# Order of the shared-expert chunk splits on the Scalar engine in the first batch, relative to the routed-expert splits

A Trainium2 kernel in raw Bass, reviewed for correctness before it was run.

## The reference

~~~python
import numpy as np
import jax
import jax.numpy as jnp
def _softmax(x, axis=-1):
    return jax.nn.softmax(x, axis=axis)
def _gelu(x):
    return jax.nn.gelu(x, approximate=True)
def _silu(x):
    return jax.nn.silu(x)
def _sigmoid(x):
    return jax.nn.sigmoid(x)
def _layernorm(x, axis=-1, eps=1e-05):
    m = jnp.mean(x, axis=axis, keepdims=True)
    v = jnp.var(x, axis=axis, keepdims=True)
    return (x - m) / jnp.sqrt(v + eps)
def _scatter_add(tgt, idx, src, axis=0):
    return tgt.at[idx].add(src)
def _segment_sum(src, seg, n):
    return jax.ops.segment_sum(src, seg, n)
kernel_name = 'mk_cond_resid_d2_seqx_r4_bbf4a2'
def setup_inputs(seed: int=0):
    np.random.seed(seed)
    _w = jnp.asarray
    def _rec_inputs():
        import jax
        import jax.numpy as jnp
        _rk = jax.random.key(seed)
        x = 7.22e-05 + 1 * jax.random.normal(jax.random.fold_in(_rk, 1), (4, 512, 256), jnp.float32)
        _lenS = 512 - jax.random.randint(jax.random.fold_in(_rk, 7), (4,), 0, max(1, 512 // 4) + 1, jnp.int32)
        _lenS2 = 512 - jax.random.randint(jax.random.fold_in(_rk, 8), (4,), 0, max(1, 512 // 4) + 1, jnp.int32)
        cond_8 = jax.random.uniform(jax.random.fold_in(_rk, 11), (4, 8), jnp.float32, 0.0, 0.999837)
        return (x, cond_8)
    x, cond_8 = _rec_inputs()
    def _L0_cond_setup():
        import jax, jax.numpy as jnp
        import numpy as np
        key = jax.random.key(seed)
        k1, k2, k3, k4, k5 = jax.random.split(key, 5)
        B, N, T, O, G = (32, 64, 256, 256, 8)
        x = jax.random.normal(k1, (B, N, T), dtype=jnp.float32)
        y = jax.random.uniform(k2, (B, G), dtype=jnp.float32)
        weight = jax.random.normal(k3, (G, O, T), dtype=jnp.float32) * (1.0 / np.sqrt(T))
        mask = jax.random.uniform(k4, (O, T), dtype=jnp.float32)
        bias = jax.random.normal(k5, (O,), dtype=jnp.float32)
        return {'x': x, 'y': y, 'weight': weight, 'mask': mask, 'bias': bias}
    _L0_cond_all = _L0_cond_setup()
    _L0_cond_in = {k: v for k, v in _L0_cond_all.items() if k in ('weight', 'mask', 'bias')}
    del _L0_cond_all
    def _L1_cond_setup():
        import jax, jax.numpy as jnp
        import numpy as np
        TOP_K = 2
        NUM_MOE_LAYERS = 12
        def _gemma_mlp(x, gate_w, up_w, down_w):
            g = jnp.einsum('bsh,hi->bsi', x, gate_w)
            u = jnp.einsum('bsh,hi->bsi', x, up_w)
            return jnp.einsum('bsi,ih->bsh', jax.nn.gelu(g, approximate=True) * u, down_w)
        key = jax.random.key(seed)
        ks = jax.random.split(key, 8)
        B, S, H, I, E = (32, 64, 256, 1024, 8)
        std = 0.02
        return {'x': jax.random.normal(ks[0], (B, S, H), jnp.float32), 'router_logits': jax.random.normal(ks[1], (B, E), jnp.float32), 'skill_gate': jax.random.normal(ks[2], (E, H, I), jnp.float32) * std, 'skill_up': jax.random.normal(ks[3], (E, H, I), jnp.float32) * std, 'skill_down': jax.random.normal(ks[4], (E, I, H), jnp.float32) * std, 'shared_gate': jax.random.normal(ks[5], (H, I), jnp.float32) * std, 'shared_up': jax.random.normal(ks[6], (H, I), jnp.float32) * std, 'shared_down': jax.random.normal(ks[7], (I, H), jnp.float32) * std}
    _L1_cond_all = _L1_cond_setup()
    _L1_cond_in = {k: v for k, v in _L1_cond_all.items() if k in ('skill_gate', 'skill_up', 'skill_down', 'shared_gate', 'shared_up', 'shared_down')}
    del _L1_cond_all
    return {'x': x, 'cond_8': cond_8, 'L0_cond_weight': _L0_cond_in['weight'], 'L0_cond_mask': _L0_cond_in['mask'], 'L0_cond_bias': _L0_cond_in['bias'], 'L1_cond_skill_gate': _L1_cond_in['skill_gate'], 'L1_cond_skill_up': _L1_cond_in['skill_up'], 'L1_cond_skill_down': _L1_cond_in['skill_down'], 'L1_cond_shared_gate': _L1_cond_in['shared_gate'], 'L1_cond_shared_up': _L1_cond_in['shared_up'], 'L1_cond_shared_down': _L1_cond_in['shared_down']}
def reference(x, cond_8, L0_cond_weight, L0_cond_mask, L0_cond_bias, L1_cond_skill_gate, L1_cond_skill_up, L1_cond_skill_down, L1_cond_shared_gate, L1_cond_shared_up, L1_cond_shared_down):
    import jax
    import jax.numpy as jnp
    def _L0_cond_ref(x, y, weight, mask, bias):
        import jax, jax.numpy as jnp
        import numpy as np
        masked_w = weight * mask[None, :, :]
        w_bot = jnp.einsum('bg,got->bot', y, masked_w)
        return jnp.einsum('bnt,bot->bno', x, w_bot) + bias
    def _L1_cond_ref(x, router_logits, skill_gate, skill_up, skill_down, shared_gate, shared_up, shared_down):
        import jax, jax.numpy as jnp
        import numpy as np
        TOP_K = 2
        NUM_MOE_LAYERS = 12
        def _gemma_mlp(x, gate_w, up_w, down_w):
            g = jnp.einsum('bsh,hi->bsi', x, gate_w)
            u = jnp.einsum('bsh,hi->bsi', x, up_w)
            return jnp.einsum('bsi,ih->bsh', jax.nn.gelu(g, approximate=True) * u, down_w)
        B = x.shape[0]
        E = skill_gate.shape[0]
        rw = jax.nn.softmax(router_logits.astype(jnp.float32), axis=-1)
        w, sel = jax.lax.top_k(rw, TOP_K)
        w = w / w.sum(axis=-1, keepdims=True)
        w = w.astype(x.dtype)
        scale = 1.0 / NUM_MOE_LAYERS
        w = scale * w + (1.0 - scale) * jax.lax.stop_gradient(w)
        dense_w = jnp.zeros((B, E), x.dtype).at[jnp.arange(B)[:, None], sel].add(w)
        def step(acc, params):
            g, u, d, we = params
            return (acc + we[:, None, None] * _gemma_mlp(x, g, u, d), None)
        out, _ = jax.lax.scan(step, jnp.zeros_like(x), (skill_gate, skill_up, skill_down, dense_w.T))
        out = out + _gemma_mlp(x, shared_gate, shared_up, shared_down)
        return out
    x = x + _L0_cond_ref(x, cond_8, L0_cond_weight, L0_cond_mask, L0_cond_bias)
    x = x + _L1_cond_ref(x, cond_8, L1_cond_skill_gate, L1_cond_skill_up, L1_cond_skill_down, L1_cond_shared_gate, L1_cond_shared_up, L1_cond_shared_down)
    return x
_drawn_inputs = setup_inputs
def setup_inputs(seed=0):
    import zlib
    import numpy as np
    out = dict(_drawn_inputs(seed))
    spreads = {}
    factors = {}
    for name, (base, spread) in spreads.items():
        noise = np.random.default_rng([zlib.crc32(name.encode()), seed]).standard_normal(out[name].shape)
        drawn = base * np.exp(spread * noise) if base else spread * noise
        out[name] = jnp.asarray(drawn.astype(out[name].dtype))
    for name, factor in factors.items():
        out[name] = (out[name] * factor).astype(out[name].dtype)
    return out
~~~

## The kernel before

This version failed with a data race:

~~~text
RaceCondition: Single-core race (core 0)
WRITE(sh_hi) without proper synchronization with prior op READ(sh_hi) which is Pool instruction #23, but this WRITE is only synchronized with Pool instructions through #20.
Prior Instruction I-3157 :  PL TensorTensor wait:S[w_hi_done]>=8 out=[dt.float32r@sh_lo_set+5376:[[6144, 128], [1, 768]]] in=[dt.float32@raw_set+5376:[[6144, 128], [1, 768]], dt.float32@sh_hi_set+5376:[[6144, 128], [1, 768]]] op=AluOpType.subtract  update:S[w_lo_done]++1
Current Instruction I-1916 : ACT TensorCopy wait:S[raw_in7]>=16 out=[dt.float32r@sh_hi_set+5376:[[6144, 128], [1, 768]]] in=[dt.float32@raw_set+5376:[[6144, 128], [1, 768]]]  update:S[w_hi_done]++1
~~~

~~~python
from contextlib import ExitStack
import concourse.bass as bass
from concourse import mybir
P = 128
F32 = mybir.dt.float32
F32R = mybir.dt.float32r
U32 = mybir.dt.uint32
ALU = mybir.AluOpType
ACT = mybir.ActivationFunctionType
AX_X = mybir.AxisListType.X
TOP_K = 2
SCALE = 1.0 / 12
LAG = 2
FINAL = 3
FIRST = 3
RAW_SLOTS = 8
RING = 8
H_SLOTS = LAG + 1
SPLIT_LEAD = 4
WARM_UP = 5
L0_STEP = 13
def build(nc, xT, cond, l0_w, l0_mask, experts, shared, outT):
    B, _, HH, T = xT.shape
    G = l0_w.shape[0]
    E, CHUNKS, _, WC = experts.shape
    D = HH * P
    L0C = HH * D
    GATE, UP, DOWN = 0, D, 2 * D
    STEPS = (1 + TOP_K) * CHUNKS
    ECH = TOP_K * CHUNKS
    OUT_PIECES = [(hh, slice(0, T)) for hh in range(HH - 1)] + [(HH - 1, slice(t, t + T // 2)) for t in (0, T // 2)]
    TOPPED = B
    ROUTED_SHIFTED = TOPPED + 1
    assert RAW_SLOTS == CHUNKS == RING and STEPS % 2 == 0 and STEPS % H_SLOTS == 0 and G == E == 8
    with ExitStack() as ctx:
        def sb(name, shape, dt=F32):
            return ctx.enter_context(nc.sbuf_tensor(name, shape, dt))
        def psum(name, shape):
            return ctx.enter_context(nc.psum_tensor(name, shape, F32))
        def sem(name):
            return ctx.enter_context(nc.semaphore(name))
        cond_row = sb("cond_row", [1, B * E])
        ones = sb("ones", [1, P])
        cond_all = sb("cond_all", [P, B, E])
        top = sb("top", [P, B, 8])
        top_idx = sb("top_idx", [P, B, 8], U32)
        shifted = sb("shifted", [P, B, 8])
        exps = sb("exps", [P, B, 8])
        exp_sum = sb("exp_sum", [P, B])
        exp_rsum = sb("exp_rsum", [P, B])
        probs = sb("probs", [P, B, 8])
        pair_sum = sb("pair_sum", [P, B])
        pair_rsum = sb("pair_rsum", [P, B])
        pair = sb("pair", [P, B, TOP_K])
        pair_rest = sb("pair_rest", [P, B, TOP_K])
        route_w = sb("route_w", [P, B * TOP_K])
        cond_cur = sb("cond_cur", [P, G])
        route_cur = sb("route_cur", [P, TOP_K])
        ident = sb("ident", [P, P])
        ident_r = sb("ident_r", [P, P], F32R)
        l0_raw = sb("l0_raw", [P, G, L0C])
        mask = sb("mask", [P, HH, D + 1])
        l0_first = sb("l0_first", [P, L0C])
        l0_hi = sb("l0_hi", [P, L0C], F32R)
        l0_lo = sb("l0_lo", [P, L0C], F32R)
        x_in = sb("x_in", [P, HH, T])
        x_hi = sb("x_hi", [P, HH, T], F32R)
        x_lo = sb("x_lo", [P, HH, T], F32R)
        x1 = sb("x1", [P, 2 * HH * T])
        x1_hi = sb("x1_hi", [P, 2 * HH * T], F32R)
        x1_lo = sb("x1_lo", [P, 2 * HH * T], F32R)
        raw = sb("raw", [P, RAW_SLOTS, WC])
        sh_hi = sb("sh_hi", [P, CHUNKS, WC], F32R)
        sh_lo = sb("sh_lo", [P, CHUNKS, WC], F32R)
        ex_hi = sb("ex_hi", [P, RING, WC], F32R)
        ex_lo = sb("ex_lo", [P, RING, WC], F32R)
        gelu = sb("gelu", [P, 2, T])
        h_hi = sb("h_hi", [P, H_SLOTS, T], F32R)
        h_lo = sb("h_lo", [P, H_SLOTS, T], F32R)
        out_sb = sb("out_sb", [P, HH, T])
        diag = out_sb[:].rearrange("p h t -> p (h t)").rearrange("p (g m) -> p g m", m=P)
        zeros = h_hi[:, H_SLOTS - 1]
        g_ps = psum("g_ps", [P, 2, T])
        u_ps = psum("u_ps", [P, 2, T])
        o_ps = psum("o_ps", [P, HH, T])
        l0_ps = psum("l0_ps", [P, HH, T])
        FINAL_PS = [l0_ps[:, 0], l0_ps[:, 1, 0:T // 2], g_ps[:, 0, 0:T // 2]]
        l0_acc = l0_ps[:, 0]
        mix_ps = u_ps[:, 1, 0:D]
        idle_ps = g_ps[:, 1]
        cond_ps = l0_ps[:, 0, 0:B * E]
        zeroed = sem("zeroed")
        ident_done = sem("ident_done")
        ident_r_done = sem("ident_r_done")
        diag_done = sem("diag_done")
        mixed = sem("mixed")
        cond_in = sem("cond_in")
        cond_spread = sem("cond_spread")
        cond_ready = sem("cond_ready")
        ones_done = sem("ones_done")
        l0_in = [sem(f"l0_in{g}") for g in range(G)]
        mask_in = [sem(f"mask_in{oh}") for oh in range(HH)]
        x_loaded = [sem(f"x_loaded{hh}") for hh in range(HH)]
        raw_in = [sem(f"raw_in{i}") for i in range(RAW_SLOTS)]
        routed = sem("routed")
        indexed = sem("indexed")
        weighed = sem("weighed")
        exp_done = sem("exp_done")
        cond_picked = sem("cond_picked")
        route_picked = sem("route_picked")
        combined = sem("combined")
        masked = sem("masked")
        l0_hi_done = sem("l0_hi_done")
        l0_lo_done = sem("l0_lo_done")
        x_hi_done = sem("x_hi_done")
        x_lo_done = sem("x_lo_done")
        l0_done = sem("l0_done")
        x1_done = sem("x1_done")
        x1_hi_done = sem("x1_hi_done")
        x1_lo_done = sem("x1_lo_done")
        w_hi_done = sem("w_hi_done")
        w_lo_done = sem("w_lo_done")
        part_hi_done = sem("part_hi_done")
        part_lo_done = sem("part_lo_done")
        g_done = sem("g_done")
        u_done = sem("u_done")
        gelu_done = sem("gelu_done")
        h_done = sem("h_done")
        h_hi_done = sem("h_hi_done")
        h_lo_done = sem("h_lo_done")
        down_done = sem("down_done")
        sum0_done = sem("sum0_done")
        out_done = sem("out_done")
        last_out_done = sem("last_out_done")
        rest_done = sem("rest_done")
        final_done = sem("final_done")
        stored = sem("stored")
        def bias_of(oh):
            return mask[:, oh, D:D + 1]
        def x1_at(t, b, hh):
            at = (b % 2) * (HH * T) + hh * T
            return t[:, bass.ds(at, T)]
        block = ctx.enter_context(nc.Block())
        @block.sync
        def _(sp):
            def load_x_half(b, hh):
                sp.dma_start(x_in[:, hh], xT[bass.ds(b, 1), :, hh].rearrange("a p t -> (a p) t")).then_inc(x_loaded[hh], 16)
            def load_x(b):
                if isinstance(b, int) and b == 1:
                    sp.wait_ge(x_hi_done, HH)
                    sp.wait_ge(x_lo_done, HH)
                else:
                    sp.wait_ge(x1_done, HH * b)
                for hh in range(HH):
                    load_x_half(b, hh)
            def load_l0(g):
                sp.dma_start(l0_raw[:, g], l0_w[g]).then_inc(l0_in[g], 16)
            def load_expert(b, j, e):
                sp.wait_ge(w_lo_done, ECH * b + CHUNKS + j - RAW_SLOTS + 1)
                src = experts[bass.ds(e, 1), j % CHUNKS].rearrange("a p w -> (a p) w")
                sp.dma_start(raw[:, j % RAW_SLOTS], src).then_inc(raw_in[j % RAW_SLOTS], 16)
            def expert_of(b, k):
                return sp.value_load(top_idx[0:1, bass.ds(b, 1), k], min_val=0, max_val=E - 1)
            def batch(b, with_next):
                if with_next and not isinstance(b, int):
                    load_x(b + 1)
                e = expert_of(b, 1)
                for j in range(CHUNKS, ECH):
                    load_expert(b, j, e)
                if with_next:
                    e = expert_of(b + 1, 0)
                    for j in range(CHUNKS):
                        load_expert(b + 1, j, e)
                for i, (hh, tokens) in enumerate(OUT_PIECES):
                    if with_next:
                        sp.wait_ge(out_done, len(OUT_PIECES) * b + i + 2)
                    elif i != 1:
                        sp.wait_ge(last_out_done, i + 1)
                    if with_next or i != 1:
                        dst = outT[bass.ds(b, 1), :, hh, tokens].rearrange("a p t -> (a p) t")
                        sp.dma_start(dst, out_sb[:, hh, tokens]).then_inc(stored, 16)
            sp.sem_inc(stored, 1)
            for g in range(2):
                load_l0(g)
            load_x_half(0, 0)
            for g in range(2, 4):
                load_l0(g)
            load_x_half(0, 1)
            for g in range(4, G):
                load_l0(g)
            for oh in range(HH):
                sp.dma_start(mask[:, oh], l0_mask[oh]).then_inc(mask_in[oh], 16)
            for c in range(CHUNKS):
                sp.dma_start(raw[:, c % RAW_SLOTS], shared[c]).then_inc(raw_in[c % RAW_SLOTS], 16)
            load_x(1)
            sp.wait_ge(indexed, B)
            e = expert_of(0, 0)
            for j in range(CHUNKS):
                load_expert(0, j, e)
            batch(0, True)
            with sp.Fori(1, B - 1) as b:
                batch(b, True)
            batch(B - 1, False)
            sp.wait_ge(stored, 16 * len(OUT_PIECES) * B + 1)
        @block.tensor
        def _(pe):
            def mix_l0(g):
                pe.wait_ge(diag_done, g + 1)
                pe.wait_ge(l0_in[g], 16)
                mm = pe.matmul(mix_ps, diag[:, g], l0_raw[:, g, D:2 * D], start=(g == 0), stop=(g == G - 1))
                if g == G - 1:
                    mm.then_inc(mixed, 1)
            def pass_x():
                pe.wait_ge(ident_r_done, 1)
                for hh in range(HH):
                    pe.wait_ge(x_hi_done, hh + 1)
                    pe.matmul(l0_ps[:, hh], ident_r[:], x_hi[:, hh], start=True, stop=False)
                    pe.wait_ge(x_lo_done, hh + 1)
                    pe.matmul(l0_ps[:, hh], ident_r[:], x_lo[:, hh], start=False, stop=False)
            def first_layer_0():
                for oh in range(HH):
                    pe.wait_ge(l0_hi_done, oh + 1)
                    for x in (x_hi, x_lo):
                        for th in range(HH):
                            at = oh * D + th * P
                            pe.matmul(l0_ps[:, oh], l0_hi[:, at:at + P], x[:, th], start=False, stop=False)
                    pe.wait_ge(l0_lo_done, oh + 1)
                    for th in range(HH):
                        at = oh * D + th * P
                        mm = pe.matmul(l0_ps[:, oh], l0_lo[:, at:at + P], x_hi[:, th], start=False, stop=(th == HH - 1))
                    mm.then_inc(l0_done, 1)
            def first_layer(b):
                pe.wait_ge(l0_hi_done, HH * b + HH)
                pe.wait_ge(l0_lo_done, HH * b + HH)
                for oh in range(HH):
                    for th in range(HH):
                        for w in (l0_hi, l0_lo):
                            if oh == 0 and w is l0_hi:
                                pe.wait_ge(x_hi_done, HH * b + th + 1)
                            at = oh * D + th * P
                            pe.matmul(l0_ps[:, oh], w[:, at:at + P], x_hi[:, th], start=(th == 0 and w is l0_hi), stop=False)
                pe.wait_ge(x_lo_done, HH * b + HH)
                for oh in range(HH):
                    for th in range(HH):
                        at = oh * D + th * P
                        mm = pe.matmul(l0_ps[:, oh], l0_hi[:, at:at + P], x_lo[:, th], start=False, stop=(th == HH - 1))
                    mm.then_inc(l0_done, 1)
            def weights(s):
                if s < CHUNKS:
                    return sh_hi[:, s], sh_lo[:, s]
                return ex_hi[:, (s - CHUNKS) % RING], ex_lo[:, (s - CHUNKS) % RING]
            def gate_up(b, s):
                n = STEPS * b + s
                w_hi, w_lo = weights(s)
                by_parts = isinstance(b, int) and b == 0 and s < FIRST
                if by_parts:
                    pass
                elif s < CHUNKS:
                    pe.wait_ge(w_lo_done, s + 1)
                else:
                    pe.wait_ge(w_lo_done, ECH * b + s + 1)
                gate, up = (g_ps[:, s % 2], GATE), (u_ps[:, s % 2], UP)
                for hh in range(HH):
                    if s == 0:
                        pe.wait_ge(x1_hi_done, HH * b + hh + 1)
                    for (ps, off), free in ((gate, gelu_done), (up, h_lo_done)):
                        if hh == 0 and (not isinstance(n, int) or n >= 2):
                            pe.wait_ge(free, n - 1)
                        at = off + hh * P
                        for w in (w_hi, w_lo):
                            if by_parts and hh == 0:
                                pe.wait_ge(part_hi_done if w is w_hi else part_lo_done, 2 * s + (off == UP) + 1)
                            pe.matmul(ps, w[:, at:at + P], x1_at(x1_hi, b, hh), start=(hh == 0 and w is w_hi), stop=False)
                for (ps, off), done in ((gate, g_done), (up, u_done)):
                    for hh in range(HH):
                        if s == 0 and off == GATE:
                            pe.wait_ge(x1_lo_done, HH * b + hh + 1)
                        at = off + hh * P
                        mm = pe.matmul(ps, w_hi[:, at:at + P], x1_at(x1_lo, b, hh), start=False, stop=(hh == HH - 1))
                    mm.then_inc(done, 1)
            def down(b, s):
                n = STEPS * b + s
                w_hi, w_lo = weights(s)
                pe.wait_ge(h_lo_done, n + 1)
                if isinstance(b, int) and b == 0 and s < FIRST:
                    pe.wait_ge(w_lo_done, s + 1)
                if s == 0:
                    pe.wait_ge(out_done, len(OUT_PIECES) * b + 1)
                closes = isinstance(b, int) and b == B - 1 and s == STEPS - FINAL - 1
                for oh in range(HH):
                    at = DOWN + oh * P
                    for i, (w, x) in enumerate(((w_hi, h_hi), (w_hi, h_lo), (w_lo, h_hi))):
                        mm = pe.matmul(o_ps[:, oh], w[:, at:at + P], x[:, s % H_SLOTS], start=(s == 0 and i == 0), stop=((closes or s == STEPS - 1) and i == 2))
                    if s == STEPS - 1 and oh == 0:
                        mm.then_inc(sum0_done, 1)
                mm.then_inc(down_done, 1)
            def final_down(s):
                w_hi, w_lo = weights(s)
                pe.wait_ge(h_lo_done, STEPS * (B - 1) + s + 1)
                if s == STEPS - FINAL:
                    pe.wait_ge(gelu_done, STEPS * B - 1)
                for ps, (oh, tokens) in zip(FINAL_PS, OUT_PIECES):
                    at = DOWN + oh * P
                    for i, (w, x) in enumerate(((w_hi, h_hi), (w_hi, h_lo), (w_lo, h_hi))):
                        mm = pe.matmul(ps, w[:, at:at + P], x[:, s % H_SLOTS, tokens], start=(s == STEPS - FINAL and i == 0), stop=(s == STEPS - 1 and i == 2))
                    if s == STEPS - 1:
                        mm.then_inc(final_done, 1)
            def batch(b, with_next):
                for s in range(STEPS):
                    if s + LAG < STEPS:
                        gate_up(b, s + LAG)
                    elif with_next:
                        gate_up(b + 1, s + LAG - STEPS)
                    if with_next or s < STEPS - FINAL:
                        down(b, s)
                    else:
                        final_down(s)
                    if with_next and s == L0_STEP:
                        first_layer(b + 1)
            def keep_warm(count):
                for _ in range(count):
                    pe.matmul(idle_ps, zeros[:, 0:P], zeros, start=True, stop=True)
            def spread_cond():
                pe.wait_ge(ones_done, 1)
                pe.wait_ge(cond_in, 16)
                pe.matmul(cond_ps, ones[:], cond_row[:], start=True, stop=True).then_inc(cond_spread, 1)
            pe.wait_ge(zeroed, 1)
            keep_warm(WARM_UP)
            spread_cond()
            keep_warm(2)
            for g in range(G):
                if g == G - 2:
                    pass_x()
                mix_l0(g)
                if g < G // 2:
                    keep_warm(1)
            first_layer_0()
            for s in range(LAG):
                gate_up(0, s)
            with pe.Fori(0, B - 1) as b:
                batch(b, True)
            batch(B - 1, False)
        @block.scalar
        def _(act):
            def split_x(b, hh):
                act.wait_ge(x_loaded[hh], 16 * b + 16)
                if hh == 0 and not isinstance(b, int):
                    act.wait_ge(l0_done, HH * b)
                act.copy(x_hi[:, hh], x_in[:, hh]).then_inc(x_hi_done, 1)
            def split_l0_0(oh):
                act.wait_ge(masked, oh + 1)
                act.copy(l0_hi[:, oh * D:(oh + 1) * D], l0_first[:, oh * D:(oh + 1) * D]).then_inc(l0_hi_done, 1)
            def split_l0(b):
                act.wait_ge(masked, HH * b + HH)
                act.copy(l0_hi[:], l0_acc).then_inc(l0_hi_done, HH)
            def split_x1(b, hh):
                act.wait_ge(x1_done, HH * b + hh + 1)
                act.copy(x1_at(x1_hi, b, hh), x1_at(x1, b, hh)).then_inc(x1_hi_done, 1)
            def split_shared(c):
                act.wait_ge(raw_in[c], 16)
                act.copy(sh_hi[:, c], raw[:, c]).then_inc(w_hi_done, 1)
            def split_part(c, off):
                act.wait_ge(raw_in[c], 16)
                act.copy(sh_hi[:, c, off:off + D], raw[:, c, off:off + D]).then_inc(w_hi_done if off == DOWN else part_hi_done, 1)
            def scale_ident(g):
                act.activation(diag[:, g], ident[:], ACT.Identity, scale=cond_all[:, 0, g:g + 1]).then_inc(diag_done, 1)
            def first_x1_hi(oh):
                act.wait_ge(l0_done, oh + 1)
                act.activation(x1_at(x1_hi, 0, oh), l0_ps[:, oh], ACT.Identity, bias=bias_of(oh)).then_inc(x1_hi_done, 1)
            def first_x1(oh):
                act.wait_ge(x1_lo_done, oh + 1)
                act.activation(x1_at(x1, 0, oh), l0_ps[:, oh], ACT.Identity, bias=bias_of(oh)).then_inc(x1_done, 1)
            def step(b, s):
                n = STEPS * b + s
                act.wait_ge(g_done, n + 1)
                act.activation(gelu[:, s % 2], g_ps[:, s % 2], ACT.Gelu_apprx_tanh).then_inc(gelu_done, 1)
                j = s - SPLIT_LEAD
                early = isinstance(b, int) and b == 0
                if early and s == 0:
                    split_part(FIRST - 1, DOWN)
                if 0 <= j < ECH:
                    act.wait_ge(raw_in[j % RAW_SLOTS], (CHUNKS // RAW_SLOTS + j // RAW_SLOTS + 1 + (ECH // RAW_SLOTS) * b) * 16)
                    act.wait_ge(down_done, STEPS * b + j + 1)
                    act.copy(ex_hi[:, j % RING], raw[:, j % RAW_SLOTS]).then_inc(w_hi_done, 1)
                act.wait_ge(h_done, n + 1)
                act.copy(h_hi[:, s % H_SLOTS], u_ps[:, s % 2]).then_inc(h_hi_done, 1)
                if early and s < HH:
                    first_x1(s)
                if early and FIRST + s < CHUNKS:
                    split_shared(FIRST + s)
            def batch(b, with_next):
                for s in range(STEPS):
                    step(b, s)
                    if with_next:
                        if s in (4, 5):
                            split_x(b + 1, s - 4)
                        if s == L0_STEP - 2:
                            split_l0(b + 1)
                        if s in (L0_STEP + 2, L0_STEP + 3):
                            split_x1(b + 1, s - L0_STEP - 2)
            act.dma_start(cond_row[:], cond).then_inc(cond_in, 16)
            act.wait_ge(ident_done, 2)
            act.copy(ident_r[:], ident[:]).then_inc(ident_r_done, 1)
            act.wait_ge(cond_ready, 1)
            for g in range(2):
                scale_ident(g)
            act.wait_ge(routed, ROUTED_SHIFTED)
            act.activation(exps[:], shifted[:], ACT.Exp).then_inc(exp_done, 1)
            for g in range(2, G):
                scale_ident(g)
            for hh in range(HH):
                split_x(0, hh)
            act.activation(gelu[:, 0, 0:8], shifted[:, 0], ACT.Gelu_apprx_tanh)
            for oh in range(HH):
                split_l0_0(oh)
            split_part(0, GATE)
            split_part(0, UP)
            first_x1_hi(0)
            split_part(1, GATE)
            first_x1_hi(1)
            split_part(1, UP)
            split_part(2, GATE)
            split_part(2, UP)
            for c in range(FIRST - 1):
                split_part(c, DOWN)
            batch(0, True)
            with act.Fori(1, B - 1) as b:
                batch(b, True)
            batch(B - 1, False)
            hh, tokens = OUT_PIECES[1]
            act.wait_ge(last_out_done, 2)
            act.dma_start(outT[B - 1, :, hh, tokens], out_sb[:, hh, tokens]).then_inc(stored, 16)
        @block.vector
        def _(dve):
            def route_top():
                dve.wait_ge(cond_spread, 1)
                dve.tensor_copy(cond_all[:].rearrange("p b e -> p (b e)"), cond_ps).then_inc(cond_ready, 1)
                dve.wait_ge(cond_ready, 1)
                for b in range(B):
                    dve.max(top[:, b], cond_all[:, b]).then_inc(routed, 1)
                dve.wait_ge(routed, TOPPED)
                dve.tensor_tensor(shifted[:], top[:], top[:, :, 0:1].to_broadcast([P, B, 8]), ALU.subtract).then_inc(routed, 1)
            def route_index():
                for b in range(B):
                    dve.max_index(top_idx[:, b], top[:, b], cond_all[:, b]).then_inc(indexed, 1)
            def route_weigh(s):
                if s == 3:
                    dve.wait_ge(exp_done, 1)
                    dve.reduce_sum(exp_sum[:], exps[:], AX_X).then_inc(weighed, 1)
                    dve.wait_ge(weighed, 1)
                    dve.reciprocal(exp_rsum[:], exp_sum[:]).then_inc(weighed, 1)
                if s == 4:
                    dve.wait_ge(weighed, 2)
                    dve.tensor_tensor(probs[:], exps[:], exp_rsum[:].unsqueeze(2).to_broadcast([P, B, 8]), ALU.mult).then_inc(weighed, 1)
                    dve.wait_ge(weighed, 3)
                    dve.tensor_tensor(pair_sum[:], probs[:, :, 0], probs[:, :, 1], ALU.add).then_inc(weighed, 1)
                if s == 5:
                    dve.wait_ge(weighed, 4)
                    dve.reciprocal(pair_rsum[:], pair_sum[:]).then_inc(weighed, 1)
                    dve.wait_ge(weighed, 5)
                    dve.tensor_tensor(pair[:], probs[:, :, 0:TOP_K], pair_rsum[:].unsqueeze(2).to_broadcast([P, B, TOP_K]), ALU.mult).then_inc(weighed, 1)
                if s == 6:
                    dve.wait_ge(weighed, 6)
                    dve.tensor_scalar(pair_rest[:], pair[:], 1.0 - SCALE, None, ALU.mult).then_inc(weighed, 1)
                    dve.wait_ge(weighed, 7)
                    dve.scalar_tensor_tensor(route_w[:].rearrange("p (b k) -> p b k", k=TOP_K), pair[:], SCALE, pair_rest[:],
                                             ALU.mult, ALU.add).then_inc(weighed, 1)
            def pick_cond(b):
                dve.tensor_copy(cond_cur[:], cond_all[:].rearrange("p b e -> p (b e)")[:, bass.ds(b * G, G)]).then_inc(cond_picked, 1)
            def half(t, oh):
                return t[:, oh * D:(oh + 1) * D]
            def combine_0(g):
                dve.wait_ge(l0_in[g], 16)
                acc, w = half(l0_first, 0), l0_raw[:, g, 0:D]
                if g == 0:
                    dve.tensor_scalar(acc, w, cond_all[:, 0, g:g + 1], None, ALU.mult).then_inc(combined, 1)
                else:
                    dve.wait_ge(combined, g)
                    dve.scalar_tensor_tensor(acc, w, cond_all[:, 0, g:g + 1], acc, ALU.mult, ALU.add).then_inc(combined, 1)
            def apply_mask_0(oh):
                dve.wait_ge(mask_in[oh], 16)
                if oh == 0:
                    dve.wait_ge(combined, G)
                    mix = half(l0_first, 0)
                else:
                    dve.wait_ge(mixed, 1)
                    mix = mix_ps
                dve.tensor_tensor(half(l0_first, oh), mix, mask[:, oh, 0:D], ALU.mult).then_inc(masked, 1)
            def split_l0_0(oh):
                dve.wait_ge(l0_hi_done, oh + 1)
                dve.tensor_tensor(half(l0_lo, oh), half(l0_first, oh), half(l0_hi, oh).bitcast(F32), ALU.subtract).then_inc(l0_lo_done, 1)
            def first_x1_lo(oh):
                dve.wait_ge(x1_hi_done, oh + 1)
                dve.scalar_tensor_tensor(x1_at(x1_lo, 0, oh), l0_ps[:, oh], bias_of(oh), x1_at(x1_hi, 0, oh).bitcast(F32), ALU.add, ALU.subtract).then_inc(x1_lo_done, 1)
            def combine(b, g):
                if g == 0:
                    dve.wait_ge(cond_picked, b)
                    dve.wait_ge(x1_done, HH * b)
                    dve.tensor_scalar(l0_acc, l0_raw[:, g], cond_cur[:, g:g + 1], None, ALU.mult).then_inc(combined, 1)
                else:
                    dve.wait_ge(combined, G * b + g)
                    dve.scalar_tensor_tensor(l0_acc, l0_raw[:, g], cond_cur[:, g:g + 1], l0_acc, ALU.mult, ALU.add).then_inc(combined, 1)
            def apply_mask(b):
                dve.wait_ge(combined, G * b + G)
                acc = l0_acc.rearrange("p (o d) -> p o d", o=HH)
                dve.tensor_tensor(acc, acc, mask[:, :, 0:D], ALU.mult).then_inc(masked, HH)
            def split_l0(b):
                dve.wait_ge(l0_hi_done, HH * b + HH)
                dve.tensor_tensor(l0_lo[:], l0_acc, l0_hi[:].bitcast(F32), ALU.subtract).then_inc(l0_lo_done, HH)
            def split_x(b, hh):
                dve.wait_ge(x_hi_done, HH * b + hh + 1)
                dve.tensor_tensor(x_lo[:, hh], x_in[:, hh], x_hi[:, hh].bitcast(F32), ALU.subtract).then_inc(x_lo_done, 1)
            def residual(b, oh):
                dve.wait_ge(l0_done, HH * b + oh + 1)
                dve.scalar_tensor_tensor(x1_at(x1, b, oh), l0_ps[:, oh], bias_of(oh), x_in[:, oh], ALU.add, ALU.add).then_inc(x1_done, 1)
            def split_x1(b, hh):
                dve.wait_ge(x1_hi_done, HH * b + hh + 1)
                dve.tensor_tensor(x1_at(x1_lo, b, hh), x1_at(x1, b, hh), x1_at(x1_hi, b, hh).bitcast(F32), ALU.subtract).then_inc(x1_lo_done, 1)
            def pick_route(b):
                dve.tensor_copy(route_cur[:], route_w[:, bass.ds(b * TOP_K, TOP_K)]).then_inc(route_picked, 1)
            def form_h(b, s):
                n = STEPS * b + s
                dve.wait_ge(gelu_done, n + 1)
                dve.wait_ge(u_done, n + 1)
                if s < CHUNKS:
                    dve.tensor_tensor(u_ps[:, s % 2], gelu[:, s % 2], u_ps[:, s % 2], ALU.mult).then_inc(h_done, 1)
                else:
                    if s == CHUNKS:
                        dve.wait_ge(route_picked, b + 1)
                    k = s // CHUNKS - 1
                    dve.scalar_tensor_tensor(u_ps[:, s % 2], gelu[:, s % 2], route_cur[:, k:k + 1], u_ps[:, s % 2], ALU.mult, ALU.mult).then_inc(h_done, 1)
            def split_h(b, s):
                n = STEPS * b + s
                dve.wait_ge(h_hi_done, n + 1)
                dve.tensor_tensor(h_lo[:, s % H_SLOTS], u_ps[:, s % 2], h_hi[:, s % H_SLOTS].bitcast(F32), ALU.subtract).then_inc(h_lo_done, 1)
            def store_ready(b):
                dve.wait_ge(stored, 16 * len(OUT_PIECES) * b + 1)
                dve.wait_ge(x1_done, HH * (b + 1))
                dve.wait_ge(sum0_done, b + 1)
                for i, (hh, tokens) in enumerate(OUT_PIECES):
                    if i == HH - 1:
                        dve.wait_ge(down_done, STEPS * b + STEPS)
                    x1_piece = x1[:, bass.ds((b % 2) * (HH * T) + hh * T + tokens.start, tokens.stop - tokens.start)]
                    dve.tensor_tensor(out_sb[:, hh, tokens], x1_piece, o_ps[:, hh, tokens], ALU.add).then_inc(out_done, 1)
            def add_rest():
                dve.wait_ge(stored, 16 * len(OUT_PIECES) * (B - 1) + 1)
                dve.wait_ge(x1_done, HH * B)
                dve.wait_ge(down_done, STEPS * B - FINAL)
                at = ((B - 1) % 2) * (HH * T)
                for hh in range(HH):
                    dve.tensor_tensor(out_sb[:, hh], x1[:, at + hh * T:at + (hh + 1) * T], o_ps[:, hh], ALU.add).then_inc(rest_done, 1)
            def add_final():
                for i, (ps, (hh, tokens)) in enumerate(zip(FINAL_PS, OUT_PIECES)):
                    dve.wait_ge(rest_done, hh + 1)
                    dve.wait_ge(final_done, i + 1)
                    dve.tensor_tensor(out_sb[:, hh, tokens], out_sb[:, hh, tokens], ps, ALU.add).then_inc(last_out_done, 1)
            def beside(b, s, with_next):
                if isinstance(b, int) and b == 0:
                    route_weigh(s)
                if s == CHUNKS - 1:
                    if isinstance(b, int) and b == 0:
                        dve.wait_ge(weighed, 8)
                    pick_route(b)
                if with_next:
                    if s == 1:
                        pick_cond(b + 1)
                    if 2 <= s < 2 + G:
                        combine(b + 1, s - 2)
                    if s == L0_STEP - 3:
                        apply_mask(b + 1)
                    if s == L0_STEP - 1:
                        split_l0(b + 1)
                    if s in (L0_STEP - 2, L0_STEP):
                        split_x(b + 1, (s - L0_STEP + 2) // 2)
                    if s in (L0_STEP + 2, L0_STEP + 3):
                        residual(b + 1, s - L0_STEP - 2)
                    if s in (L0_STEP + 4, L0_STEP + 5):
                        split_x1(b + 1, s - L0_STEP - 4)
            def batch(b, with_next):
                for s in range(1, STEPS):
                    if not with_next and s == STEPS - 1:
                        add_rest()
                    form_h(b, s)
                    beside(b, s, with_next)
                    split_h(b, s)
                if with_next:
                    form_h(b + 1, 0)
                    split_h(b + 1, 0)
                    store_ready(b)
                else:
                    add_final()
            dve.sem_inc(out_done, 1)
            route_top()
            for g in range(5):
                combine_0(g)
            split_x(0, 0)
            combine_0(5)
            split_x(0, 1)
            for g in range(6, G):
                combine_0(g)
            for oh in range(HH):
                apply_mask_0(oh)
            for oh in range(HH):
                split_l0_0(oh)
            for oh in range(HH):
                first_x1_lo(oh)
            route_index()
            form_h(0, 0)
            split_h(0, 0)
            batch(0, True)
            with dve.Fori(1, B - 1) as b:
                batch(b, True)
            batch(B - 1, False)
        @block.gpsimd
        def _(pool):
            def split_weights(hi_done, count, slot, hi, lo):
                pool.wait_ge(hi_done, count)
                pool.tensor_tensor(lo, raw[:, slot], hi.bitcast(F32), ALU.subtract).then_inc(w_lo_done, 1)
            def split_part(count, c, off):
                pool.wait_ge(part_hi_done, count)
                pool.tensor_tensor(sh_lo[:, c, off:off + D], raw[:, c, off:off + D], sh_hi[:, c, off:off + D].bitcast(F32), ALU.subtract).then_inc(part_lo_done, 1)
            def split_down(c):
                pool.wait_ge(w_hi_done, c + 1)
                pool.tensor_tensor(sh_lo[:, c, DOWN:DOWN + D], raw[:, c, DOWN:DOWN + D], sh_hi[:, c, DOWN:DOWN + D].bitcast(F32), ALU.subtract).then_inc(w_lo_done, 1)
            pool.memset(zeros.bitcast(U32), 0).then_inc(zeroed, 1)
            pool.memset(ones[:], 1.0).then_inc(ones_done, 1)
            pool.memset(ident[:], 1.0).then_inc(ident_done, 1)
            pool.wait_ge(ident_done, 1)
            pool.affine_select(ident[:], ident[:], [[-1, P]], ALU.is_equal, 0.0, base=0, channel_multiplier=1).then_inc(ident_done, 1)
            for c in range(FIRST):
                for i, off in enumerate((GATE, UP)):
                    split_part(2 * c + i + 1, c, off)
            for c in range(FIRST):
                split_down(c)
            for c in range(FIRST, CHUNKS):
                split_weights(w_hi_done, c + 1, c, sh_hi[:, c], sh_lo[:, c])
            with pool.Fori(0, B) as b:
                for j in range(ECH):
                    split_weights(w_hi_done, ECH * b + CHUNKS + j + 1, j % RAW_SLOTS, ex_hi[:, j % RING], ex_lo[:, j % RING])
def kernel(**inputs):
    import numpy as np
    import concourse.bacc as bacc
    from concourse.bass_utils import run_bass_kernel_spmd
    def pack(gate, up, down):
        E, H, I = gate.shape
        rows = lambda a: a.reshape(E, H // P, P, I // P, P).transpose(0, 3, 2, 1, 4).reshape(E, I // P, P, H)
        return np.concatenate([rows(gate), rows(up), down.reshape(E, I // P, P, H)], axis=-1)
    def by_halves(w):
        w = w.reshape(*w.shape[:-2], HH, P, HH, P)
        return np.moveaxis(w, (-1, -4, -2, -3), (-4, -3, -2, -1)).reshape(*w.shape[:-4], P, HH * D)
    a = {k: np.asarray(v) for k, v in inputs.items()}
    B, T, D = a["x"].shape
    G = a["L0_cond_weight"].shape[0]
    HH = D // P
    arrays = {
        "xT": a["x"].transpose(0, 2, 1).reshape(B, HH, P, T).transpose(0, 2, 1, 3),
        "cond": a["cond_8"].reshape(1, -1),
        "l0_w": by_halves(a["L0_cond_weight"]),
        "l0_mask": np.concatenate([by_halves(a["L0_cond_mask"]).reshape(P, HH, D).transpose(1, 0, 2),
                                   a["L0_cond_bias"].reshape(HH, P, 1)], axis=-1),
        "experts": pack(a["L1_cond_skill_gate"], a["L1_cond_skill_up"], a["L1_cond_skill_down"]),
        "shared": pack(a["L1_cond_shared_gate"][None], a["L1_cond_shared_up"][None], a["L1_cond_shared_down"][None])[0],
    }
    arrays = {k: np.ascontiguousarray(v) for k, v in arrays.items()}
    nc = bacc.Bacc("TRN2", target_bir_lowering=False, num_devices=1)
    args = [nc.dram_tensor(k, v.shape, mybir.dt.from_np(v.dtype), kind="ExternalInput").ap() for k, v in arrays.items()]
    outT = nc.dram_tensor("outT", (B, P, HH, T), F32, kind="ExternalOutput").ap()
    build(nc, *args, outT)
    r = run_bass_kernel_spmd(nc, [arrays], core_ids=[0])
    out = r.results[0]["outT"]
    return np.ascontiguousarray(out.transpose(0, 3, 2, 1).reshape(B, T, D))
~~~

## The change

The Scalar engine rounds each weight chunk to a float32r high part and counts it on `w_hi_done`. GpSimd uses that count to decide which chunk's low part it may form next. The change issues all remaining shared chunks in batch 0 during steps 0 to `SPLIT_LEAD - 1`, with two of them in the last of those steps, so every shared chunk is counted before the first routed-expert chunk. A new assert ties `FIRST`, `SPLIT_LEAD` and `CHUNKS` together so that the schedule covers exactly eight chunks.

~~~diff
--- before.py
+++ after.py
@@ -30,9 +30,9 @@
     ECH = TOP_K * CHUNKS
     OUT_PIECES = [(hh, slice(0, T)) for hh in range(HH - 1)] + [(HH - 1, slice(t, t + T // 2)) for t in (0, T // 2)]
     TOPPED = B
     ROUTED_SHIFTED = TOPPED + 1
-    assert RAW_SLOTS == CHUNKS == RING and STEPS % 2 == 0 and STEPS % H_SLOTS == 0 and G == E == 8
+    assert RAW_SLOTS == CHUNKS == RING and STEPS % 2 == 0 and STEPS % H_SLOTS == 0 and G == E == 8 and FIRST + SPLIT_LEAD + 1 == CHUNKS
     with ExitStack() as ctx:
         def sb(name, shape, dt=F32):
             return ctx.enter_context(nc.sbuf_tensor(name, shape, dt))
         def psum(name, shape):
@@ -385,10 +385,12 @@
                 act.wait_ge(h_done, n + 1)
                 act.copy(h_hi[:, s % H_SLOTS], u_ps[:, s % 2]).then_inc(h_hi_done, 1)
                 if early and s < HH:
                     first_x1(s)
-                if early and FIRST + s < CHUNKS:
+                if early and s < SPLIT_LEAD:
                     split_shared(FIRST + s)
+                if early and s == SPLIT_LEAD - 1:
+                    split_shared(FIRST + SPLIT_LEAD)
             def batch(b, with_next):
                 for s in range(STEPS):
                     step(b, s)
                     if with_next:
~~~

## The check

The check is the build for the chip, then a run in the instruction-level simulator with its race detector on. The run must end, and the outputs must be finite and agree with the reference within bounds. The ways it can end:

A. it passes
B. a data race: two accesses to the same memory (SBUF, PSUM or DRAM) that nothing orders, a PSUM bank conflict among them
C. a semaphore race: a wait that different increments can meet, or an increment or clear that is not ordered with a wait and can change what the wait sees
D. deadlock or hang: instructions wait on each other for ever, whether the build finds the cycle, the simulator stops, or the run times out
E. NaN or inf turns up in an output or on the way
F. wrong values: finite, but they differ from the reference by more than the check allows
G. a read of memory that was never written or still holds another tile's data, or an access out of bounds
H. the build refuses the kernel: no space, an operand or instruction that the hardware rules do not allow, or a check of the builder such as low-precision accumulation
I. the chip stops the program with an error

## The review, before the run

**`w_hi_done` order (the old fault).** GpSimd waits for `c + 1` before reading `sh_hi[:, c]`, so the n-th increment must belong to chunk n-1.
- Before: DOWN 0 and 1 gave 1 and 2, DOWN 2 in step 0 gave 3, and `split_shared(3..6)` in steps 0 to 3 gave 4 to 7. In step 4 the expert copy `j=0` then gave 8, ahead of `split_shared(7)`. That matches the reported race.
- Now: step 3 runs `split_shared(6)` for 7 and `split_shared(7)` for 8. Step 4's expert copy gives 9, and GpSimd waits for `ECH*0 + 8 + 0 + 1 = 9`.
- Later batches add 16 each, matching `ECH * b + CHUNKS + j + 1`.
- Chunks 3, 4, 5, 6 and 7 are each issued once. The assert holds: 3+4+1 = 8.

**New waiting.** `split_shared(7)` waits only for `raw_in[7] >= 16`, from a load issued in the prologue without a wait.
- Step 4 of Scalar needs `gate_up(0,4)`, hence `w_lo_done >= 5`, hence `split_shared(4)` in step 1.
- `gate_up(0,7)` needs 8, now available after step 3.
- No cycle appears.

**`raw` reuse.** `load_expert(b,j)` waits for `16b + j + 1`, the low split of the slot's previous holder.
- Slot 7 is refilled only after GpSimd's chunk-7 subtraction, which itself waited for Scalar's copy.
- Scalar's `raw_in` threshold `(2 + j//8 + 2b)*16` agrees with one shared load and two expert loads per batch.

**`ex_hi`/`ex_lo` reuse.** The Scalar copy waits for `down_done >= 24b + j + 1`.
- For `j >= 8` this is exactly the step that last read the slot. For `j < 8` it is later than needed.
- PE has passed `down(b, s-4)` by Scalar step `s`, so this does not block.

**Partial chunks 0 to 2.** Six `part_hi_done` and six `part_lo_done` increments come in the order that `2*s + (off == UP) + 1` expects. `down(0,0)` comes after `gate_up(0,2)`, which in the loop waits for `w_lo_done >= 3`, so the DOWN parts of all three chunks are ready.

**Code past the old stopping point.**
- `x_hi` for batch 1 has no direct `l0_done` wait in `split_x(1, 0)`. Scalar already waited for `l0_done >= 2` in `first_x1_hi`, so PE has finished with it.
- `l0_ps[:,0]` serves as accumulator. `combine` waits for `x1_done >= HH*b`, and PE overwrites it only after `l0_lo_done`.
- `weighed` runs 1 to 8 over steps 3 to 6, and `pick_route(0)` waits for 8.
- `h_hi`/`h_lo` have three slots. `h_done` for step n follows `gate_up(n)`, which PE issues after `down(n-3)`.
- `o_ps`: `down(b,0)` waits for `out_done >= 3b + 1`, which is the seed of 1 plus three per batch.
- `stored`: 1 + 48 per batch. Vector waits for `48b + 1` and Sync ends on 193, with the last middle piece sent by Scalar.

**Last batch.**
- `final_down(21)` waits for `gelu_done >= 95`, so `g_ps[:,0]` is free after step 22.
- `l0_ps` is free through `x1_done` and `x1_hi_done`.
- `add_rest` waits for `down_done >= 93`, which is step 20's increment.
- `final_done` gets one increment for each of three pieces in three different banks.

**PSUM.** Four tensors of two 2 KiB banks fill the eight banks. Scalar reads and Vector accesses of one `u_ps` bank alternate through `h_done` and `h_hi_done`. The skill's PSUM page says any two engines on one bank and quadrant collide; no such pair is left unordered here.

**Numerics.** Arithmetic is unchanged: three float32r products per matmul with fp32 accumulation, and the chunk values do not depend on the order of the splits. Shapes and SBUF use are unchanged.

**Least trusted place.** The batch 0 to batch 1 hand-over has integer-`b` special cases that drop waits, and the old run stopped before it could exercise all of them. The transitive chains above close each one found.

A 89%, B 4%, C 1%, D 2%, E 0.5%, F 2%, G 0.5%, H 0.5%, I 0.5%

Forecast: A.

## The result

The version passed the check. It also gave the right result on a Trainium2 chip.

## Why

The two runs differ only in where the Scalar engine issues the last shared chunk, so the pair decides the main point. The earlier version stopped with a race on `sh_hi`, at offset 5376 in rows of 768. 5376 / 768 = 7, so both accesses are to chunk 7. The Pool read had waited for `w_hi_done` >= 8, and the Scalar write of the same chunk was not ordered before it.

**Why the old count was wrong.** GpSimd reads chunk c after `split_weights(w_hi_done, c + 1, c, sh_hi[:, c], sh_lo[:, c])`. That is sound only if chunk c's own increment is among the first c + 1, which over all chunks means that increment c + 1 belongs to chunk c.
- The three DOWN parts give 1 to 3, and `split_shared(3)` to `split_shared(6)` in steps 0 to 3 give 4 to 7.
- In the old step 4 the expert copy stands earlier in `step` than `split_shared`. Since `j = s - SPLIT_LEAD` is 0 there, the expert copy gave 8 and chunk 7 gave 9.
- GpSimd could therefore pass its wait for 8 on an increment from another buffer.

**Why the new count is right.** `if early and s == SPLIT_LEAD - 1:` runs `split_shared(FIRST + SPLIT_LEAD)` in step 3, after chunk 6. Chunk 7 gives 8, and the first expert copy in step 4 gives 9, the value GpSimd waits for with b = 0 and j = 0. Each later batch adds 16 increments, and `ECH * b + CHUNKS + j + 1` moves by the same 16.

**Why the earlier issue does not stall.**
- The copy waits only for `raw_in[7]` >= 16, which comes from a prologue load with no semaphore wait of its own.
- Slot 7 is refilled once `w_lo_done` reaches 8, which is chunk 7's subtraction. That subtraction follows Scalar's copy, so the new order also protects `raw`.
- On the tensor engine `gate_up(0, 7)` needs `w_lo_done` >= 8. That chain leads back to Scalar's step 3, which apart from the load on `raw_in[7]` needs no weight chunk later than 6.

**Other risky places, by reading and by the pass.**
- `ex_hi` is rewritten only after `down_done` reaches `STEPS * b + j + 1`. For j of 8 and above this is the step that last read the slot.
- `l0_ps[:, 0]` is also the accumulator. `combine` waits for `x1_done`, and `first_layer` waits for `l0_lo_done` before overwriting it.
- `out_sb` also holds `diag`, and `h_hi`'s last slot also holds `zeros`. Both are read only by early tensor-engine work, which is ahead of the tensor-engine results that the later writers wait for.

**Slips that would break it (not run).**
- Placing the extra call at the end of step 4 would restore the old order.
- Calling it before `split_shared(6)` would give chunk 7 increment 7, so GpSimd could read chunk 6 too soon.
- Raising `SPLIT_LEAD` alone is stopped by the new assert, since 3 + 5 + 1 is not 8.

**Not settled.** No run removes any of the other waits, so the evidence does not show which of them are needed. It also does not show the cost in time of moving the copy.

## On a chip

The Trainium skill's page "Trainium Kernel Development and Optimization" lists the engines as unsynchronised, with different clock rates. Here one Trainium2 run also gave the right result, which supports the ordering but does not by itself exclude a rare interleaving; the ordering argument rests on the code.

## The review in hindsight

The forecast was right. The step that decided it was the count: "Step 4's expert copy gives 9, and GpSimd waits for `ECH*0 + 8 + 0 + 1 = 9`." It first reproduced the old fault from the same count, with the expert copy giving 8 ahead of `split_shared(7)`, and then checked that the new call adds no cycle and that `raw` slot 7 cannot be refilled early.

There is a gap. The review leaves out some of the storage shared under two names: `diag` inside `out_sb`, `zeros` inside `h_hi`, and `mix_ps` and `cond_ps` inside PSUM tensors. They are ordered, for instance `first_layer_0` waits for `l0_hi_done`, which follows the masked read of `mix_ps`. That chain was left unstated; the review's closing line about transitive chains speaks of the hand-over from batch 0 to batch 1.

## What to carry to other kernels

When one counting semaphore is raised for several buffers and a reader picks its buffer by the count, list the increments in the producer's program order and match each number to the buffer the reader takes. Do this again whenever two streams of work on the producer are interleaved or a lead distance changes, because a wait can be met by the right number from the wrong buffer. An assert that ties the schedule constants together can stop the build when one of them is later changed alone; it does not check the order of the calls, so the count still has to be listed.
